# A change to a kernel

A Trainium2 kernel in raw Bass. Each change is traced through the code before it is run; then its result is given, and at the end why.

## The inputs

From the reference program:

~~~python
kernel_name = 'mk_gnn_preln_d2_gnn_r16_4d0414'
~~~

The reference program's inputs, by name, type and shape:

~~~text
x: float32 [6250, 128]
src: int32 [200000]
dst: int32 [200000]
L0_gnn_ln1_w: float32 [128]
L0_gnn_ln1_b: float32 [128]
L0_gnn_W_att: float32 [128, 130]
L0_gnn_hr_w: float32 [130, 128]
L0_gnn_hr_b: float32 [128]
L0_gnn_in_w: float32 [128]
L0_gnn_in_b: float32 [128]
L0_gnn_w1: float32 [128, 512]
L0_gnn_b1: float32 [512]
L0_gnn_w2: float32 [512, 128]
L0_gnn_b2: float32 [128]
L1_gnn_W1: float32 [128, 128]
L1_gnn_b1: float32 [128]
L1_gnn_g1: float32 [128]
L1_gnn_be1: float32 [128]
L1_gnn_W2: float32 [128, 128]
L1_gnn_b2: float32 [128]
L1_gnn_g2: float32 [128]
L1_gnn_be2: float32 [128]
L1_gnn_W3: float32 [128, 128]
L1_gnn_b3: float32 [128]
~~~

## The kernel

This version passes the check below. Parts that the changes do not touch are left out, as marked.

~~~python
import concourse.bass as bass
from concourse import mybir
from concourse.alu_op_type import AluOpType as ALU
from contextlib import ExitStack
F32 = mybir.dt.float32
BF16 = mybir.dt.bfloat16
FP16 = mybir.dt.float16
I32 = mybir.dt.int32
ACT = mybir.ActivationFunctionType
AX = mybir.AxisListType
ds = bass.ds
P = 128
D = 128
N = 6250
E = 200000
NT = -(-N // P)
NP = NT * P
N_LAST = N - (NT - 1) * P
H, DH = 10, 13
HD = H * DH
# ... lines 21 to 24 left out
GE = GC * P
NG = -(-E // GE)
EP = NG * GE
EJ = EP // P
SUB = 32
NS = NP // SUB
HALF = 4
NA = SUB // HALF
NH = NP // HALF
SC = 2
SW = SC * P
STRIP = NT * SUB
KEYS = NT * HALF
KSTEP = 256
TC = 35
TW = TC * P
COARSE = 56
FRONT = 16
EX = -(-(E + TW) // (16 * P)) * 16 * P
EXJ = EX // P
NOWHERE = NP
TAB = NP + P
# ... lines 47 to 49 left out
UN = 4
GRP = 512
# ... lines 52 to 56 left out
WD = 64
MID = WD // 2
WA = HD + H + 1
# ... lines 60 to 65 stand in the diff
    dram = lambda name, shape, dt: nc.dram_tensor(name, shape, dt).ap()
    dst_pad = dram("dst_pad", (FRONT + EX + FRONT,), I32)
    src_pad = dram("src_pad", (EX,), I32)
    edge_key = dram("edge_key", (EX, 2), F32)
    ft_tab = dram("ft_tab", (TAB, HD), F32)
    row_tab = dram("row_tab", (NG, 4, 512), FP16)
    agg_tab = dram("agg_tab", (TAB, WA), F32)
    edge_score = dram("edge_score", (EX, H), F32)
    adj = dram("adj", (NS, P, STRIP), BF16)
# ... lines 75 to 78 left out
    with top:
        def sb(name, shape, dt, on=top):
            return on.enter_context(nc.sbuf_tensor(name, shape, dt))
        def pb(name, shape, dt, on):
            return on.enter_context(nc.psum_tensor(name, shape, dt))
        held = []
        def sem(name):
            held.append(nc.alloc_semaphore(name))
            return held[-1]
# ... lines 88 to 91 left out
        x_sb = sb("x_sb", [P, NT, D], F32)
        ident = sb("ident", [P, P], F32)
        ident_bf = sb("ident_bf", [P, P], BF16)
        ones = sb("ones", [P, P], F32)
        eps = sb("eps", [P, 1], F32)
# ... lines 97 to 101 left out
        irr_part = sb("irr_part", [1, 1], F32)
        irregular = sb("irregular", [1, 1], I32)
        g = dict(dst_pad=dst_pad, src_pad=src_pad, edge_key=edge_key, ft_tab=ft_tab, row_tab=row_tab,
                 agg_tab=agg_tab, edge_score=edge_score, adj=adj, hn_dram=hn_dram,
                 max_tab=max_tab, parts_tab=parts_tab, out=out, x_sb=x_sb, ident=ident, ident_bf=ident_bf, ones=ones,
                 eps=eps, dis_col=dis_col,
# ... lines 108 to 114 stand in the diff
            stage_over()
            attention(nc, t, sb, pb, sem, g)
            stage_over()
        g["hT"] = sb("hT", [D, NP], F32)
        with ExitStack() as mid:
            g["agg_sb"] = sb("agg_sb", [P, NT, HD], F32, mid)
            normalise(nc, t, sb, pb, sem, g)
# ... lines 122 to 127 left out
def settle(engine, steps_taken):
    engine.sem_inc(steps_taken, 1)
# ... lines 130 to 133 left out
class Chain:
    def __init__(self, engine, semaphore, base=0):
        self.engine, self.sem, self.n, self.base = engine, semaphore, 0, base
    def __call__(self, ins):
        self.n += 1
        ins.then_inc(self.sem, 1)
        self.engine.wait_ge(self.sem, self.base + self.n)
# ... lines 141 to 161 stand in the diff
        by_group = sb("by_group", [GH, 2, GE], I32, c)
        of_group_f = sb("of_group_f", [GH, 2, GE], F32, c)
        thr = sb("thr", [P, NH + 1], FP16, c)
# ... lines 165 to 168 left out
        bases = sb("bases", [1, NG], I32, c)
# ... lines 170 to 175 left out
        group_rows = sb("group_rows", [GH, 2, 4, 512], FP16, c)
        place = sb("place", [P, 1], F32, c)
# ... lines 178 to 183 stand in the diff
        filled = sem("filled")
        pads_out = sem("pads_out")
        lists_in = sem("lists_in")
        x_in = sem("x_in")
        keys_made = sem("keys_made")
        keys_out = sem("keys_out")
# ... lines 190 to 194 left out
        turned = sem("turned")
        turned_out = sem("turned_out")
        rows_made = sem("rows_made")
        rows_out = sem("rows_out")
# ... lines 199 to 204 stand in the diff
        block = c.enter_context(nc.Block())
        @block.gpsimd
        def _(pool):
            link = Chain(pool, pool_chain)
            nc.gpsimd.iota(row_no[:], [[0, 1]], base=0, channel_multiplier=1, allow_small_or_imprecise_dtypes=True)
            nc.gpsimd.iota(place[:], [[0, 1]], base=0, channel_multiplier=1, allow_small_or_imprecise_dtypes=True)
            nc.gpsimd.iota(thr[:], [[HALF, NH + 1]], base=0, channel_multiplier=0,
                           allow_small_or_imprecise_dtypes=True)
# ... lines 213 to 219 stand in the diff
            sp.wait_ge(filled, 1)
            for k in range(0, NT - 1, 8):
                sp.dma_start(x_sb[:, k:k + 8, :], t["x"][k * P:(k + 8) * P, :].rearrange("(b p) d -> p b d", p=P)
                             ).then_inc(x_in, 16)
            sp.dma_start(x_sb[0:N_LAST, NT - 1, :], t["x"][(NT - 1) * P:N, :]).then_inc(x_in, 16)
            sp.dma_start(dst_pad[FRONT:FRONT + E].rearrange("(a b) -> a b", a=16),
                         t["dst"].rearrange("(a b) -> a b", a=16)).then_inc(pads_out, 16)
            sp.dma_start(src_pad[0:E].rearrange("(a b) -> a b", a=16),
                         t["src"].rearrange("(a b) -> a b", a=16)).then_inc(pads_out, 16)
            tail = EX - E + FRONT
            sp.dma_start(dst_pad[FRONT + E:FRONT + EX + FRONT].rearrange("(a b) -> a b", a=16),
                         fill_no[:, 0:tail // 16]).then_inc(pads_out, 16)
            sp.dma_start(src_pad[E:EX].rearrange("(a b) -> a b", a=16),
# ... lines 233 to 242 stand in the diff
            sp.dma_start(nxt_s[:], dst_pad[FRONT + 1:FRONT + 1 + EP].rearrange("(p j) -> p j", p=P)
                         ).then_inc(lists_in, 16)
            sp.dma_start(lasts[0:1, NG - 1:NG], dst_pad[FRONT + E - 1:FRONT + E].rearrange("(a b) -> a b", a=1)
                         ).then_inc(lists_in, 16)
            with nc.allow_non_contiguous_dma(reason="first and last destination of every group"):
                of_group = dst_pad[FRONT:FRONT + EP].rearrange("(g e) -> e g", e=GE)
                sp.dma_start(lasts[0:1, 0:NG - 1], of_group[GE - 1:GE, 0:NG - 1]).then_inc(lists_in, 16)
                sp.dma_start(bases[0:1, :], of_group[0:1, :]).then_inc(lists_in, 16)
# ... lines 251 to 264 left out
        def _(dve):
# ... lines 266 to 291 left out
            nc.vector.tensor_copy(of_group_f[:], by_group[:]).then_inc(by_group_f, 1)
            nc.vector.memset(delta_f[:], 0.0)
# ... lines 294 to 301 stand in the diff
                    dve.wait_ge(below_used, j - BELOW + 1)
                nc.vector.tensor_scalar(below[:, j % BELOW, :], thr[:], coarse[:, j:j + 1], None, ALU.is_gt
                                        ).then_inc(below_made, 1)
# ... lines 305 to 315 stand in the diff
            def turned_to(table, n):
                h, c0 = n // 2, 4 * (n % 2)
                return table[:, h * GH:(h + 1) * GH, c0:c0 + 4].rearrange("p g c -> p c g")
            for n in range(4):
                dve.wait_ge(turned, n + 1)
                nc.vector.tensor_copy(turned_to(src_all, n), turned_bank(n)).then_inc(turned_out, 1)
# ... lines 322 to 335 left out
            dve.wait_ge(counts_summed, 1)
            for q, (t0, m) in enumerate(CQ):
# ... lines 338 to 345 stand in the diff
            link(nc.vector.tensor_tensor(strips, start_f[:, 1:NH + 1], start_f[:, 0:NH], ALU.subtract))
            link(nc.vector.tensor_tensor(spans, last_f[:], base_f[:], ALU.subtract))
            link(nc.vector.tensor_scalar(spans, spans, float(WD - 1), None, ALU.is_gt))
# ... lines 349 to 359 stand in the diff
            pe.wait_ge(spots_made, 1)
            nc.tensor.transpose(base_ps[0:5, 0:P], spot_cols[:], ident[:]).then_inc(spots_turned, 1)
# ... lines 362 to 371 left out
            for n in range(4):
# ... lines 373 to 375 left out
                for k in range(4):
                    last = nc.tensor.transpose(features["T_ps"][:, n % 2, k * GH:(k + 1) * GH],
                                               of_group_f[:, h, c0 + k:GE:GC], ident[0:GH, 0:GH])
                last.then_inc(turned, 1)
            pe.wait_ge(falls_made, 1)
# ... lines 381 to 386 stand in the diff
    link(last)
    settle(dve, tick)
    for b in range(BATCH):
        last = nc.vector.bn_aggr(ln["mv"][:, b, :], ln["st"][:, b, :])
# ... lines 391 to 393 left out
def node_features(nc, t, sb, pb, sem, g, ln_batch, c):
    x_sb, ident, eps, hn_dram, ft_tab = (g[k] for k in ("x_sb", "ident", "eps", "hn_dram", "ft_tab"))
# ... lines 396 to 439 left out
        def body(i, first, more):
            link = Chain(dve, second_chain, 5 * i)
            dve.wait_ge(h_done, i + 1)
            link(layer_norm_stats(nc, dve, link, b_, lambda b: h[:, b, :], tick))
            nc.vector.tensor_tensor(u[:], h[:], b_["mv"][:, :, 0:1].to_broadcast(wide), ALU.subtract).then_inc(var2, 1)
            if more:
                settle(dve, tick)
                x_link = x_stats(i + 1)
            dve.wait_ge(sd2, i + 1)
            dve.wait_ge(var2, i + 1)
            link(nc.vector.reciprocal(b_["rs"][:], b_["sd"][:]))
            link(nc.vector.tensor_tensor(u[:], u[:], b_["rs"][:].unsqueeze(2).to_broadcast(wide), ALU.mult))
            if more:
                x_scale(i + 1, x_link)
            if first:
                dve.wait_ge(w_in, 48)
            link(nc.vector.tensor_tensor(u[:], u[:], lnw[:].unsqueeze(1).to_broadcast(wide), ALU.mult))
            if not first:
                dve.wait_ge(hn_out, 16 * i)
            nc.vector.tensor_tensor(hn[:], u[:], lnb[:].unsqueeze(1).to_broadcast(wide), ALU.add).then_inc(hn_done, 1)
            dve.wait_ge(hnT_ps, i + 1)
            nc.vector.tensor_copy(hnT[:, 0:4, :].rearrange("f b p -> f (b p)"), T_ps[:, 0, :])
            nc.vector.tensor_copy(hnT[:, 4:7, :].rearrange("f b p -> f (b p)"), T_ps[:, 1, 0:384]).then_inc(hnT_sb, 1)
        x_scale(0, x_stats(0))
        batches(dve, body)
    def scalar(act):
        def rectify(i):
# ... lines 467 to 469 left out
            for b in range(BATCH):
                last = nc.scalar.activation(h[:, b, :], x_sb[:, ds(i * BATCH + b, 1), :], ACT.Relu,
                                            bias=a["nb"][:, b:b + 1], scale=a["rs"][:, b:b + 1])
            last.then_inc(h_done, 1)
        def body(i, first, more):
            act.wait_ge(var2, i + 1)
            nc.scalar.activation(b_["sd"][:], b_["mv"][:, :, 1], ACT.Sqrt, bias=eps[:]).then_inc(sd2, 1)
            if more:
                rectify(i + 1)
            act.wait_ge(ft_done, i + 1)
            if not first:
                act.wait_ge(ft_out, 16 * i)
            for q, n in ((0, 3), (1, 3), (2, 1)):
                last = nc.scalar.copy(ft[:, 3 * q:3 * q + n, :].rearrange("p b f -> p (b f)"), ft_ps[:, q, 0:n * HD])
            last.then_inc(ft_sb, 1)
        rectify(0)
        batches(act, body)
    def tensor(pe):
        pe.wait_ge(w_in, 48)
        def body(i, first):
            pe.wait_ge(hn_done, i + 1)
            for b in range(BATCH):
                last = nc.tensor.transpose(T_ps[:, b // 4, (b % 4) * P:(b % 4 + 1) * P], hn[:, b, :], ident[:])
            last.then_inc(hnT_ps, 1)
            pe.wait_ge(hnT_sb, i + 1)
            if not first:
                pe.wait_ge(ft_sb, i)
            for b in range(BATCH):
                last = nc.tensor.matmul(ft_ps[:, b // 3, (b % 3) * HD:(b % 3 + 1) * HD], hnT[:, b, :], w_att[:],
                                        start=True, stop=True)
            last.then_inc(ft_done, 1)
        rounds(pe, NB, body)
    def tensor_free(pe):
        pe.wait_ge(ft_sb, NB)
# ... lines 504 to 522 stand in the diff
        prod = sb("prod", [P, GC, HD], F32, c)
        score = sb("score", [P, 2, GC * H + 1], F32, c)
        most = sb("most", [1, 2], F32, c)
        signs = sb("signs", [1, 2], F32, c)
        shift = sb("shift", [P, 2, 2], F32, c)
        fade = sb("fade", [WD, 2, 2], F32, c)
# ... lines 529 to 538 stand in the diff
        strip = sb("strip", [P, 2, NT, NA, HALF], BF16, c)
        iota_ps = pb("iota_ps", [P, 512], F32, c)
# ... lines 541 to 543 left out
        agg_ps = pb("agg_ps", [WD, 512], F32, c)
        most_ps = pb("most_ps", [P, 512], F32, c)
# ... lines 546 to 563 stand in the diff
            def __init__(self, n, j, u):
                self.n, self.j, self.u, self.s = n, j, u, u % 2
            def at(self, d):
                u = self.u + d
                return Group(self.n + d, self.j + u // UN, u % UN)
            def exists(self):
                return not isinstance(self.n, int) or 0 <= self.n < NG
            def after(self, d):
                return not isinstance(self.n, int) or self.n >= d
            def column(self, table, width=1):
                return (table[:, width * self.n:width * (self.n + 1)] if isinstance(self.n, int) else
                        table[:, ds(width * self.n, width)])
        def steps(engine, body, ahead):
            for n in range(2 * UN):
                body(Group(n, n // UN, n % UN))
            with engine.Fori(2, NG // UN - 1) as j:
                for u in range(UN):
                    body(Group(j * UN + u, j, u))
            for n in range(NG - UN, NG + ahead):
                body(Group(n, n // UN, n % UN))
        @block.sync
        def _(sp):
            sp.wait_ge(consts, 4)
            def store(o, base):
                sp.wait_ge(res_done, o.n + 1)
                if o.after(1):
# ... lines 590 to 627 stand in the diff
        @block.gpsimd
        def _(pool):
            nc.gpsimd.iota(iota_sb[:, 0:KEYS], [[1, KEYS]], base=0, channel_multiplier=0,
# ... lines 631 to 639 stand in the diff
                    pool.wait_ge(terms_done, n - UN + 1)
                for k in range(GC):
# ... lines 642 to 645 left out
        def _(dve):
# ... lines 647 to 649 left out
            nc.vector.memset(rows[:], 1.0).then_inc(consts, 1)
            nc.vector.memset(fade[:], 1.0).then_inc(consts, 1)
            for s in range(2):
                nc.vector.memset(terms[:, s, :, WA - 1:WA], 1.0).then_inc(consts, 1)
            dve.wait_ge(iotas, 1)
# ... lines 655 to 678 stand in the diff
                if k.after(2):
                    dve.wait_ge(spread, k.n - 1)
                nc.vector.tensor_reduce(most[:, k.s:k.s + 1], most_ps[0:1, 0:P], AX.X, ALU.max).then_inc(most_done, 1)
            def products(k, c0, n):
                by_half = lambda a: a.rearrange("p (a c) f -> p a c f", a=2)[:, :, c0:c0 + n, :]
                nc.vector.tensor_tensor(by_half(prod[:]), ftd_ps[:, :, 0:n * HD].rearrange("p a (c f) -> p a c f", f=HD),
                                        by_half(fts[k.u][:]), ALU.mult).then_inc(prod_done, 1)
# ... lines 686 to 704 left out
            def last_products(k):
# ... lines 706 to 708 left out
                if k.after(2):
                    dve.wait_ge(exp_done, k.n - 1)
                nc.vector.tensor_reduce(score[:, k.s, 0:GC * H], prod[:].rearrange("p c (h d) -> p (c h) d", d=DH),
                                        AX.X, ALU.add).then_inc(score_done, 1)
                dve.wait_ge(score_done, k.n + 1)
                if k.after(2):
                    dve.wait_ge(turned, k.n - 1)
# ... lines 716 to 724 stand in the diff
                if two.exists():
                    highest(two)
                if k.exists():
                    for q in range(1, 4):
                        key_one_hots(k, q)
                if one.exists():
                    first_products(one)
                if two.exists():
                    weighted(two)
                    if two.after(1):
# ... lines 735 to 752 stand in the diff
                    act.wait_ge(adj_done, 4 * (k.n - 1))
                act.wait_ge(dist_l_done, k.n + 1)
                nc.scalar.activation(ohl[:, k.s, LD:NA * SC, :], dist_l[:], ACT.Relu, bias=1.0, scale=-1.0
                                     ).then_inc(ohl_done, 1)
            def destination_rows(k):
                act.wait_ge(near_done, k.n + 1)
                if k.after(UN):
                    act.wait_ge(ftd_done, 4 * (k.n - UN + 1))
# ... lines 761 to 767 left out
            def numerators(k):
# ... lines 769 to 773 left out
                nc.scalar.activation(terms[:, k.s, :, HD:HD + H],
                                     score[:, k.s, 0:GC * H].rearrange("p (c h) -> p c h", h=H), ACT.Exp,
                                     bias=shift[:, k.s, 0:1], scale=RS).then_inc(exp_done, 1)
                if k.after(1):
                    nc.scalar.activation(fade[:, k.s, 0:1], shift[0:WD, k.s, 0:1], ACT.Exp,
                                         bias=shift[0:WD, 1 - k.s, 1:2]).then_inc(fade_done, 1)
# ... lines 780 to 789 left out
            def body(k):
                one, two, three = k.at(1), k.at(-2), k.at(-3)
                if one.exists():
                    low_distances(one)
                if three.exists():
                    result(three)
                if k.exists():
                    if k.after(2):
                        act.wait_ge(strip_out[k.s], 16 * (k.j * (UN // 2) + k.u // 2))
                    copy_quarter(k, 0)
                if two.exists():
                    numerators(two)
                if k.exists():
                    copy_quarter(k, 1)
                if one.exists():
                    destination_rows(one)
                if k.exists():
                    copy_quarter(k, 2)
                if one.exists():
                    low_one_hots(one)
                if k.exists():
                    copy_quarter(k, 3)
                    act.wait_ge(strip_done, 4 * k.n + 4)
                    act.dma_start(adj[ds(k.n, 1)].rearrange("a p s -> (a p) s"),
                                  strip[:, k.s].rearrange("p t a d -> p (t a d)")).then_inc(strip_out[k.s], 16)
                if one.exists():
                    destination_columns(one)
            zero = Group(0, 0, 0)
# ... lines 818 to 823 left out
        def _(pe):
            def count(k, q):
# ... lines 826 to 830 left out
                for a in range(QS):
                    for m in range(SC):
                        n = q * QC + a * SC + m
                        last = nc.tensor.matmul(adj_ps[q % 2][:, a * KEYS:(a + 1) * KEYS], ohl[:, k.s, n, :],
# ... lines 835 to 841 stand in the diff
            def closeness(k):
                pe.wait_ge(ohdT_done, k.n + 1)
# ... lines 844 to 846 left out
                last.then_inc(close_done, 1)
            def destination_features(k, c0, n):
                for m in range(n):
                    for half in range(2):
                        at = slice(half * WD, (half + 1) * WD)
# ... lines 852 to 865 left out
            def broadcast_highest(k):
                pe.wait_ge(most_done, k.n + 1)
                if k.after(1):
                    pe.wait_ge(shift_done, k.n)
                nc.tensor.matmul(most_ps[:, P:P + 2], most[:, k.s:k.s + 1].to_broadcast([1, P]), signs[:],
                                 start=True, stop=True).then_inc(spread, 1)
            def turn_highest(k):
                pe.wait_ge(top_done, k.n + 1)
                if k.after(1):
# ... lines 875 to 889 stand in the diff
                if k.after(1):
                    pe.wait_ge(res_done, k.n)
# ... lines 892 to 906 left out
            def body(k):
                one, two, nxt = k.at(-1), k.at(-2), k.at(1)
                if k.exists():
                    count(k, 0)
                if two.exists():
                    broadcast_highest(two)
                if k.exists():
                    count(k, 1)
                if nxt.exists():
                    nearness(nxt)
                if k.exists():
                    count(k, 2)
                    count(k, 3)
                if one.exists():
                    last_features(one)
                if nxt.exists():
                    closeness(nxt)
                if two.exists():
# ... lines 925 to 932 stand in the diff
                    last_sum(two)
# ... lines 934 to 941 stand in the diff
def normalise(nc, t, sb, pb, sem, g):
    agg_tab, agg_sb, dis_col, ones, irr_part, irregular = (g[k] for k in (
        "agg_tab", "agg_sb", "dis_col", "ones", "irr_part", "irregular"))
    with ExitStack() as c:
# ... lines 946 to 956 left out
        def _(sp):
# ... lines 958 to 961 left out
        def _(dve):
# ... lines 963 to 972 left out
            low = odd[:, 0:NT * H].rearrange("p (t h) -> p t h", h=H)
# ... lines 974 to 992 left out
    src_pad, dst_pad, ft_tab, edge_score, max_tab, agg_sb, dis_col, ident, irregular = (g[k] for k in (
        "src_pad", "dst_pad", "ft_tab", "edge_score", "max_tab", "agg_sb", "dis_col", "ident", "irregular"))
# ... lines 995 to 1006 left out
        spread = sb("ga_spread", [P, 3, 4, P], F32, c)
# ... lines 1008 to 1010 left out
        most = sb("ga_most", [P, NT, H], F32, c)
        node_no = sb("ga_node_no", [P, NT], F32, c)
        tile_no = sb("ga_tile_no", [P, NT], F32, c)
        iota = sb("ga_iota", [P, P], F32, c)
        zero = sb("ga_zero", [P, H], F32, c)
# ... lines 1016 to 1164 left out
    agg_sb, hn_dram, x_sb, ident, ones, eps, hT = (g[k] for k in (
        "agg_sb", "hn_dram", "x_sb", "ident", "ones", "eps", "hT"))
# ... lines 1167 to 1212 left out
            def body(i, first):
                if not first:
                    sp.wait_ge(s["var"], i)
                    settle(sp, s["tick_sp"])
                sp.dma_start(hn[:], hn_dram[ds(i * BW, BW), :].rearrange("(b p) f -> p b f", p=P)).then_inc(s["hn_in"], 16)
# ... lines 1218 to 1441 left out
def convolutions(nc, t, sb, pb, sem, g):
    (adj, x_sb, ident, ident_bf, dis_col, eps, hT, out, src_pad, dst_pad, parts_tab, irregular) = (g[k] for k in (
        "adj", "x_sb", "ident", "ident_bf", "dis_col", "eps", "hT", "out", "src_pad", "dst_pad", "parts_tab",
        "irregular"))
    NCH = EP // P
    L = 4
# ... lines 1448 to 1452 left out
        bias = sb("cv_bias", [D, L], F32, c)
# ... lines 1454 to 1464 left out
        scale = sb("cv_scale", [D, 1], F32, c)
# ... lines 1466 to 1469 left out
        rows = sb("cv_rows", [P, 3, D], BF16, c)
# ... lines 1471 to 1473 left out
        iota = sb("cv_iota", [P, P], F32, c)
# ... lines 1475 to 1800 left out
~~~

## The check

Each version is built for the chip and then run in the instruction-level simulator with its race detector on. The run must end, and the outputs must be finite and agree with the reference within bounds. A version can fail by a data race, a semaphore race, a deadlock, NaN or inf, wrong values, a read of memory that it has not written, or a refusal by the build. The simulator fills memory that was never written with NaN and refuses most reads of bytes that still belong to an earlier tile.

## Change 1, to the kernel above

~~~diff
--- before.py
+++ after.py
@@ -60,6 +60,7 @@
 BACK = 7
 FAINT = 1.0e-26
 BELOW = 4
+BLOCKS = -(-NH // P)
 CQ = ((0, 393), (393, 392), (785, 392), (1177, 392))
 def gnn_program(nc, t):
     out = t["out"]
@@ -108,7 +109,9 @@
                  irr_part=irr_part, irregular=irregular)
         with ExitStack() as lists:
             g["src_all"] = sb("src_all", [P, NG, GC], I32, lists)
-            g["sched"] = sb("sched", [1, NG, NA + 4], I32, lists)
+            g["sched"] = sb("sched", [1, NG // UN, 2 * UN], I32, lists)
+            g["key_cols"] = sb("key_cols", [P, NG, NA, SC], F32, lists)
+            g["low_cols"] = sb("low_cols", [P, NG, NA, SC], F32, lists)
             g["shared"] = sb("shared", [WD, NG], F32, lists)
             g["spots"] = sb("spots", [5, P], FP16, lists)
             prelude(nc, t, sb, pb, sem, g, ln_batch)
@@ -141,21 +144,21 @@
 def prelude(nc, t, sb, pb, sem, g, ln_batch):
     dst_pad, src_pad, edge_key, ft_tab, row_tab, agg_tab = (g[k] for k in (
         "dst_pad", "src_pad", "edge_key", "ft_tab", "row_tab", "agg_tab"))
-    x_sb, ident, ident_bf, ones, eps, irr_part, src_all, sched, shared, spots = (
-        g[k] for k in ("x_sb", "ident", "ident_bf", "ones", "eps", "irr_part", "src_all", "sched", "shared", "spots"))
+    x_sb, ident, ident_bf, ones, eps, irr_part, src_all, sched, shared, spots, key_cols, low_cols = (
+        g[k] for k in ("x_sb", "ident", "ident_bf", "ones", "eps", "irr_part", "src_all", "sched", "shared", "spots",
+                       "key_cols", "low_cols"))
     with ExitStack() as c:
         fill_no = sb("fill_no", [16, 512], I32, c)
         fill_zero = sb("fill_zero", [16, 512], I32, c)
         fill_neg = sb("fill_neg", [1, FRONT], I32, c)
-        zero_f = sb("zero_f", [P, TAB // P // 2 * WA], F32, c)
+        zero_f = sb("zero_f", [P, TAB // P // 5 * WA], F32, c)
         dst_p = sb("dst_p", [P, EXJ], I32, c)
         src_p = sb("src_p", [P, EXJ], I32, c)
         dst_s = sb("dst_s", [P, EJ], I32, c)
-        hi = sb("hi", [P, EXJ], I32, c)
-        lo = sb("lo", [P, EXJ], I32, c)
         strip_of = sb("strip_of", [P, EXJ], I32, c)
         keys = sb("keys", [P, EXJ, 2], F32, c)
-        kf = sb("kf", [P, EXJ], F32, c)
+        hi = key_cols[:].rearrange("p n a c -> p (n a c)")[:, 0:EXJ].bitcast(I32)
+        kf = low_cols[:].rearrange("p n a c -> p (n a c)")[:, 0:EXJ]
         coarse = sb("coarse", [P, EJ // COARSE], F32, c)
         nxt_s = sb("nxt_s", [P, EJ], I32, c)
         falls = sb("falls", [P, EJ], F32, c)
@@ -178,6 +181,10 @@
         row_no = sb("row_no", [P, 1], F32, c)
         side = sb("side", [P, 2], F32, c)
         spot_cols = sb("spot_cols", [P, 5], F32, c)
+        strip_no = sb("strip_no", [P, P], F32, c)
+        start_at = sb("start_at", [P, BLOCKS], I32, c)
+        key_rows = sb("key_rows", [P, BELOW, SW, 2], F32, c)
+        keys_ps = pb("keys_ps", [P, 512], F32, c)
         cnt_ps = pb("cnt_ps", [P, 512], F32, c)
         base_ps = pb("base_ps", [P, 512], F32, c)
         pool_const = sem("pool_const")
@@ -199,6 +206,13 @@
         spots_made = sem("spots_made")
         spots_turned = sem("spots_turned")
         counts_summed = sem("counts_summed")
+        starts_made = sem("starts_made")
+        starts_turned = sem("starts_turned")
+        start_at_made = sem("start_at_made")
+        key_rows_in = [sem(f"key_rows_in{b}") for b in range(BLOCKS)]
+        keys_turned = sem("keys_turned")
+        key_cols_made = sem("key_cols_made")
+        low_cols_made = sem("low_cols_made")
         dve_chain = sem("prelude_dve_chain")
         pool_chain = sem("prelude_pool_chain")
         features = node_features(nc, t, sb, pb, sem, g, ln_batch, c)
@@ -213,7 +227,18 @@
             link(nc.gpsimd.memset(ident[:], 0.0))
             link(nc.gpsimd.affine_select(out=ident[:], in_=ident[:], compare_op=ALU.not_equal, fill=1.0,
                                          base=0, pattern=[[-1, P]], channel_multiplier=1))
+            nc.gpsimd.iota(strip_no[:], [[KSTEP, P]], base=0, channel_multiplier=0, allow_small_or_imprecise_dtypes=True)
             nc.gpsimd.tensor_copy(ident_bf[:], ident[:]).then_inc(pool_const, 1)
+            by_start = edge_key.rearrange("e (k o) -> (e k) o", o=1)
+            pool.wait_ge(start_at_made, 1)
+            pool.wait_ge(keys_out, 16)
+            for b in range(BLOCKS):
+                m = min(P, NH - b * P)
+                if b >= BELOW:
+                    pool.wait_ge(keys_turned, b - BELOW + 1)
+                nc.gpsimd.indirect_dma_start(key_rows[0:m, b % BELOW].rearrange("p e k -> p (e k)"), None, by_start,
+                                             bass.IndirectOffsetOnAxis(start_at[0:m, b:b + 1], 0)
+                                             ).then_inc(key_rows_in[b], 16)
         @block.sync
         def _(sp):
             features["weights"](sp)
@@ -233,10 +258,10 @@
                          fill_zero[:, 0:(EX - E) // 16]).then_inc(pads_out, 16)
             sp.dma_start(dst_pad[0:FRONT].rearrange("(a b) -> a b", a=1), fill_neg[:]).then_inc(pads_out, 16)
             sp.dma_start(ft_tab[NP:TAB, :], zero_f[:, 0:HD]).then_inc(pads_out, 16)
-            for k in range(2):
-                sp.dma_start(agg_tab.rearrange("(p b) w -> p b w", p=P)[:, k * (TAB // P // 2):(k + 1) * (TAB // P // 2), :]
+            for k in range(5):
+                sp.dma_start(agg_tab.rearrange("(p b) w -> p b w", p=P)[:, k * (TAB // P // 5):(k + 1) * (TAB // P // 5), :]
                              .rearrange("p b w -> p (b w)"), zero_f[:]).then_inc(pads_out, 16)
-            sp.wait_ge(pads_out, 8 * 16)
+            sp.wait_ge(pads_out, 11 * 16)
             sp.dma_start(dst_p[:], dst_pad[FRONT:FRONT + EX].rearrange("(p j) -> p j", p=P)).then_inc(lists_in, 16)
             sp.dma_start(src_p[:], src_pad.rearrange("(p j) -> p j", p=P)).then_inc(lists_in, 16)
             sp.dma_start(dst_s[:], dst_pad[FRONT:FRONT + EP].rearrange("(p j) -> p j", p=P)).then_inc(lists_in, 16)
@@ -294,8 +319,9 @@
             nc.vector.memset(sched[:], 0)
             link(nc.vector.tensor_copy(base_f[:], bases[:]))
             nc.vector.tensor_tensor(delta_f[:, 1:NG], base_f[:, 1:NG], base_f[:, 0:NG - 1], ALU.subtract)
-            nc.vector.tensor_copy(sched[:, :, NA], bases[:])
-            nc.vector.tensor_copy(sched[:, BACK:NG, NA + 1], bases[:, 0:NG - BACK])
+            nc.vector.tensor_copy(sched[:, :, 0:UN], bases[:].rearrange("o (j u) -> o j u", u=UN))
+            nc.vector.tensor_copy(sched[:, 2:, UN:], bases[:, 2 * UN - BACK:NG - BACK].rearrange("o (j u) -> o j u", u=UN))
+            nc.vector.tensor_copy(sched[:, 1, 2 * UN - 1:], bases[:, 0:1])
             link(nc.vector.tensor_copy(coarse[:], dst_s[:].rearrange("p (j c) -> p j c", c=COARSE)[:, :, 0]))
             for j in range(EJ // COARSE):
                 if j >= BELOW:
@@ -305,11 +331,11 @@
             link(nc.vector.tensor_tensor(falls[:], dst_s[:], nxt_s[:], ALU.is_gt))
             nc.vector.tensor_reduce(falls_n[:], falls[:], AX.X, ALU.add).then_inc(falls_made, 1)
             nc.vector.tensor_single_scalar(strip_of[:], dst_p[:], 2, ALU.logical_shift_right)
-            nc.vector.tensor_single_scalar(hi[:], src_p[:], 7, ALU.logical_shift_right)
-            link(nc.vector.tensor_scalar(lo[:], src_p[:], P - 1, None, ALU.bitwise_and))
-            link(nc.vector.scalar_tensor_tensor(kf[:], strip_of[:], float(KSTEP - HALF), dst_p[:], ALU.mult, ALU.add))
-            nc.vector.tensor_copy(keys[:, :, 1], lo[:])
-            nc.vector.scalar_tensor_tensor(keys[:, :, 0], hi[:], float(HALF), kf[:], ALU.mult, ALU.add
+            link(nc.vector.tensor_single_scalar(hi, src_p[:], 7, ALU.logical_shift_right))
+            link(nc.vector.tensor_scalar(src_p[:], src_p[:], P - 1, None, ALU.bitwise_and))
+            link(nc.vector.scalar_tensor_tensor(kf, strip_of[:], float(KSTEP - HALF), dst_p[:], ALU.mult, ALU.add))
+            nc.vector.tensor_copy(keys[:, :, 1], src_p[:])
+            nc.vector.scalar_tensor_tensor(keys[:, :, 0], hi, float(HALF), kf, ALU.mult, ALU.add
                                            ).then_inc(keys_made, 1)
             def turned_bank(n):
                 return features["T_ps"][:, n % 2, 0:4 * GH].rearrange("p (c g) -> p c g", c=4)
@@ -338,8 +364,7 @@
                 last = nc.vector.tensor_scalar(start_f[:, t0:t0 + m], features["ft_ps"][0:1, q, 0:m] if q < 3
                                                else cnt_ps[0:1, 0:m], -1.0, 0.0, ALU.add, ALU.max)
             link(last)
-            nc.vector.tensor_scalar(sched[:, :, 0:NA], start_f[:, 0:NH].rearrange("o (g a) -> o g a", a=NA), float(COARSE),
-                                    None, ALU.mult)
+            settle(dve, starts_made)
             nc.vector.tensor_scalar(shared[:], base_ps[0:WD, 0:NG], row_no[0:WD, :], None, ALU.is_equal)
             spans, strips = odd[:, 0:NG], odd[:, NG:NG + NH]
             nc.vector.tensor_copy(last_f[:], lasts[:])
@@ -349,11 +374,32 @@
             link(nc.vector.tensor_scalar(strips, strips, float(SW - COARSE) / COARSE, None, ALU.is_gt))
             link(nc.vector.tensor_reduce(irr_part[:], odd[:], AX.X, ALU.add))
             nc.vector.tensor_tensor(irr_part[:], irr_part[:], base_ps[0:1, NG:NG + 1], ALU.add)
+            dve.wait_ge(starts_turned, 1)
+            nc.vector.memset(start_at[:], 0)
+            nc.vector.tensor_scalar(start_at[:, 0:BLOCKS - 1], cnt_ps[:, 0:BLOCKS - 1], 2.0 * COARSE, None, ALU.mult)
+            nc.vector.tensor_scalar(start_at[0:NH % P, BLOCKS - 1:], cnt_ps[0:NH % P, BLOCKS - 1:BLOCKS], 2.0 * COARSE, None,
+                                    ALU.mult).then_inc(start_at_made, 1)
+            for b in range(BLOCKS):
+                m = min(P, NH - b * P)
+                to = key_cols[:, b * P // NA:(b * P + m) // NA].rearrange("p g a c -> p c (g a)")
+                turned_keys = keys_ps[:, 0:SC * m].rearrange("p (c n) -> p c n", c=SC)
+                dve.wait_ge(keys_turned, b + 1)
+                if not b:
+                    dve.wait_ge(keys_made, 1)
+                nc.vector.scalar_tensor_tensor(to, turned_keys, -float(KSTEP * P * b),
+                                               strip_no[:, 0:m].unsqueeze(1).to_broadcast([P, SC, m]), ALU.add, ALU.subtract
+                                               ).then_inc(key_cols_made, 1)
         @block.scalar
         def _(act):
             act.wait_ge(filled, 1)
             act.wait_ge(x_in, 16 * 7)
             features["scalar"](act)
+            for b in range(BLOCKS):
+                m = min(P, NH - b * P)
+                to = low_cols[:, b * P // NA:(b * P + m) // NA].rearrange("p g a c -> p c (g a)")
+                act.wait_ge(key_cols_made, b + 1)
+                nc.scalar.copy(to, keys_ps[:, SC * m:2 * SC * m].rearrange("p (c n) -> p c n", c=SC)
+                               ).then_inc(low_cols_made, 1)
         @block.tensor
         def _(pe):
             pe.wait_ge(pool_const, 1)
@@ -381,6 +427,23 @@
             nc.tensor.matmul(base_ps[:, 0:NG], ones[0:1, :], delta_f[:], start=True, stop=True)
             nc.tensor.matmul(base_ps[:, NG:NG + 1], ones[:], falls_n[:], start=True, stop=True
                              ).then_inc(counts_summed, 1)
+            pe.wait_ge(starts_made, 1)
+            for b in range(BLOCKS):
+                m = min(P, NH - b * P)
+                last = nc.tensor.matmul(cnt_ps[0:m, b:b + 1], start_f[0:1, b * P:b * P + m], ones[0:1, 0:1],
+                                        start=True, stop=True)
+            last.then_inc(starts_turned, 1)
+            for b in range(BLOCKS):
+                m = min(P, NH - b * P)
+                pe.wait_ge(key_rows_in[b], 16)
+                if b:
+                    pe.wait_ge(low_cols_made, b)
+                for f in range(2):
+                    for k in range(SC):
+                        at = (f * SC + k) * m
+                        last = nc.tensor.transpose(keys_ps[:, at:at + m], key_rows[0:m, b % BELOW, k * P:(k + 1) * P, f],
+                                                   ident[0:m, 0:m])
+                last.then_inc(keys_turned, 1)
 def layer_norm_stats(nc, dve, link, ln, rows, tick):
     for b in range(BATCH):
         last = nc.vector.bn_stats(ln["st"][:, b, :], rows(b))
@@ -504,19 +567,17 @@
     return dict(weights=weights, sync=sync, vector=vector, scalar=scalar, tensor=tensor, tensor_free=tensor_free,
                 ft_ps=ft_ps, T_ps=T_ps)
 def attention(nc, t, sb, pb, sem, g):
-    edge_key, ft_tab, row_tab, agg_tab, adj, sched, src_all, shared, ident, spots = (g[k] for k in (
-        "edge_key", "ft_tab", "row_tab", "agg_tab", "adj", "sched", "src_all", "shared", "ident", "spots"))
+    ft_tab, row_tab, agg_tab, adj, sched, src_all, shared, ident, spots, key_cols, low_cols = (g[k] for k in (
+        "ft_tab", "row_tab", "agg_tab", "adj", "sched", "src_all", "shared", "ident", "spots", "key_cols", "low_cols"))
     LD = 6
     QS = 2
     QC = QS * SC
     HC = GC // 2
     RS = float(DH) ** -0.5
-    EK = 256
     with ExitStack() as c:
         win = sb("win", [P, UN, HD], F32, c)
         rows = sb("rows", [5, UN, 512], FP16, c)
-        ek = sb("ek", [NA * SC, UN, P, 2], F32, c)
-        low = sb("low", [P, 2, NA * SC], F32, c)
+        low = sb("low", [P, 2, NA * SC - LD], F32, c)
         fts = [sb(f"fts{u}", [P, GC, HD], F32, c) for u in range(UN)]
         ohdT = sb("ohdT", [P, UN, 512], F32, c)
         oh = sb("oh", [P, UN, HC, 2, WD], F32, c)
@@ -529,10 +590,8 @@
         move = sb("move", [WD, 2, 2], F32, c)
         terms = sb("terms", [P, 2, GC, WA], F32, c)
         res = sb("res", [WD, UN, WA], F32, c)
-        kk = sb("kk", [P, 2, NA * SC], F32, c)
         iota_sb = sb("iota_sb", [P, KEYS + P], F32, c)
         lo_iota = sb("lo_iota", [P, P], FP16, c)
-        strip_no = sb("strip_no", [P, NH], F32, c)
         ohk = sb("ohk", [P, 2, NA * SC, KEYS], BF16, c)
         ohl = sb("ohl", [P, 2, NA * SC, P], BF16, c)
         dist_l = sb("dist_l", [P, NA * SC - LD, P], BF16, c)
@@ -546,18 +605,17 @@
         iotas = sem("iotas")
         consts = sem("consts")
         win_in = [sem(f"win_in{u}") for u in range(UN)]
-        rows_in = [sem(f"rows_in{u}") for u in range(UN)]
-        ek_in = [sem(f"ek_in{u}") for u in range(UN)]
+        rows_in = [sem(f"rows_in{h}") for h in range(2)]
         gathered = [sem(f"gathered{u}") for u in range(UN)]
         strip_out = [sem(f"strip_out{u}") for u in range(2)]
         (agg_out, keys_done, dist_l_done, ohl_done, adj_done, strip_done, near_done, ohdT_done, close_done,
          oh_done, ftd_done, prod_done, score_done, top_done, turned, most_done, spread, shift_done, exp_done,
-         fade_done, moves_done, ek_turned, prepared, terms_done, agg_done, res_done, tick_sp,
+         fade_done, moves_done, lows_done, terms_done, agg_done, res_done, tick_sp,
          tick_pe) = (
             sem("at_" + s) for s in (
                 "agg_out", "keys_done", "dist_l_done", "ohl_done", "adj_done", "strip_done", "near_done",
                 "ohdT_done", "close_done", "oh_done", "ftd_done", "prod_done", "score_done", "top_done",
-                "turned", "most_done", "spread", "shift_done", "exp_done", "fade_done", "moves_done", "ek_turned", "prepared", "terms_done",
+                "turned", "most_done", "spread", "shift_done", "exp_done", "fade_done", "moves_done", "lows_done", "terms_done",
                 "agg_done", "res_done", "tick_sp", "tick_pe"))
         block = c.enter_context(nc.Block())
         class Group:
@@ -590,38 +648,36 @@
                     settle(sp, tick_sp)
                     sp.wait_ge(agg_out, 16 * o.n)
                 sp.dma_start(agg_tab[ds(base, WD), :], res[:, o.u, :]).then_inc(agg_out, 16)
-            def body(k):
-                line = sched[:, k.n, :] if isinstance(k.n, int) else sched[:, ds(k.n, 1), :].rearrange("a n w -> a (n w)")
-                _, at = nc.values_load_multi_w_load_instructions(
-                    line[:, 0:NA], engines=[mybir.EngineType.SP], min_val=0, max_val=E,
-                    skip_runtime_bounds_check_because="counts of edges, at most E")
+            def four(j):
+                line = sched[:, j, :] if isinstance(j, int) else sched[:, ds(j, 1), :].rearrange("a n w -> a (n w)")
                 _, base = nc.values_load_multi_w_load_instructions(
-                    line[:, NA:NA + 2], engines=[mybir.EngineType.SP], min_val=0, max_val=NP,
+                    line, engines=[mybir.EngineType.SP], min_val=0, max_val=NP,
                     skip_runtime_bounds_check_because="node numbers, at most NP")
-                old = k.at(-UN)
-                if old.exists():
-                    settle(sp, tick_sp)
-                    sp.wait_ge(ftd_done, 4 * old.n + 4)
-                    settle(sp, tick_sp)
-                sp.dma_start(win[:, k.u, :], ft_tab[ds(base[0], WD), :].unsqueeze(0).to_broadcast([2, WD, HD])
-                             ).then_inc(win_in[k.u], 16)
-                if old.exists():
-                    sp.wait_ge(close_done, old.n + 1)
-                    settle(sp, tick_sp)
-                sp.dma_start(rows[0:4, k.u, :], row_tab[k.n] if isinstance(k.n, int) else
-                             row_tab[ds(k.n, 1)].rearrange("a r e -> (a r) e")).then_inc(rows_in[k.u], 16)
-                if old.exists():
-                    sp.wait_ge(ek_turned, old.n + 1)
-                    settle(sp, tick_sp)
-                for a in range(NA):
-                    sp.dma_start(ek[SC * a:SC * (a + 1), k.u].rearrange("c p k -> c (p k)"),
-                                 edge_key[ds(at[a], SW), :].rearrange("(c p) k -> c (p k)", c=SC)).then_inc(ek_in[k.u], 16)
-                done = k.at(-BACK)
-                if done.exists():
-                    store(done, base[1])
-            steps(sp, body, 0)
+                for u in range(UN):
+                    k = Group(j * UN + u, j, u)
+                    if u % 2 == 0:
+                        if not isinstance(j, int) or j:
+                            settle(sp, tick_sp)
+                            sp.wait_ge(close_done, k.n - UN + 2)
+                            settle(sp, tick_sp)
+                        pair = row_tab[k.n:k.n + 2] if isinstance(j, int) else row_tab[ds(k.n, 2)]
+                        sp.dma_start(rows[0:4, u:u + 2, :], pair.rearrange("g r e -> r g e")).then_inc(rows_in[u // 2], 16)
+                    old = k.at(-UN)
+                    if old.exists():
+                        settle(sp, tick_sp)
+                        sp.wait_ge(ftd_done, 4 * old.n + 4)
+                        settle(sp, tick_sp)
+                    sp.dma_start(win[:, u, :], ft_tab[ds(base[u], WD), :].unsqueeze(0).to_broadcast([2, WD, HD])
+                                 ).then_inc(win_in[u], 16)
+                    done = k.at(-BACK)
+                    if done.exists():
+                        store(done, base[UN + u])
+            for j in range(2):
+                four(j)
+            with sp.Fori(2, NG // UN) as j:
+                four(j)
             for n in range(NG - BACK, NG):
-                store(Group(n, n // UN, n % UN), sp.value_load(sched[0:1, n, NA:NA + 1], min_val=0, max_val=NP))
+                store(Group(n, n // UN, n % UN), sp.value_load(sched[0:1, n // UN, n % UN:n % UN + 1], min_val=0, max_val=NP))
             sp.wait_ge(agg_out, 16 * NG)
             for u in range(2):
                 sp.wait_ge(strip_out[u], 16 * (NG // 2))
@@ -631,9 +687,8 @@
                            allow_small_or_imprecise_dtypes=True)
             nc.gpsimd.iota(iota_sb[:, KEYS:KEYS + P], [[1, P]], base=0, channel_multiplier=0,
                            allow_small_or_imprecise_dtypes=True)
-            nc.gpsimd.iota(lo_iota[:], [[1, P]], base=0, channel_multiplier=0, allow_small_or_imprecise_dtypes=True)
-            nc.gpsimd.iota(strip_no[:], [[KSTEP, NH]], base=0, channel_multiplier=0,
-                           allow_small_or_imprecise_dtypes=True).then_inc(iotas, 1)
+            nc.gpsimd.iota(lo_iota[:], [[1, P]], base=0, channel_multiplier=0, allow_small_or_imprecise_dtypes=True
+                           ).then_inc(iotas, 1)
             for n in range(NG):
                 u = n % UN
                 if n >= UN:
@@ -655,24 +710,18 @@
             nc.vector.tensor_copy(iota_ps[:, 0:KEYS + P], iota_sb[:]).then_inc(consts, 1)
             dve.wait_ge(consts, 8)
             key_no, lo_no = iota_ps[:, 0:KEYS], iota_ps[:, KEYS:KEYS + P]
-            def prepare(k):
-                dve.wait_ge(ek_turned, k.n + 1)
-                nc.vector.tensor_tensor(kk[:, k.s, :].rearrange("p (a c) -> p a c", c=SC),
-                                        most_ps[:, EK:EK + NA * SC].rearrange("p (a c) -> p a c", c=SC),
-                                        k.column(strip_no, NA).unsqueeze(2).to_broadcast([P, NA, SC]), ALU.subtract)
-                if k.after(2):
-                    dve.wait_ge(dist_l_done, k.n - 1)
-                nc.vector.tensor_copy(low[:, k.s, :], most_ps[:, EK + NA * SC:EK + 2 * NA * SC]).then_inc(prepared, 1)
+            def columns(table, k):
+                return (table[:, k.n] if isinstance(k.n, int) else table[:, ds(k.n, 1)].rearrange("p n a c -> p (n a) c")
+                        ).rearrange("p a c -> p (a c)")
             def low_one_hots(k):
-                dve.wait_ge(prepared, k.n + 1)
                 if k.after(2):
                     dve.wait_ge(adj_done, 4 * (k.n - 1))
                 nc.vector.tensor_tensor(ohl[:, k.s, 0:LD, :], lo_no.unsqueeze(1).to_broadcast([P, LD, P]),
-                                        low[:, k.s, 0:LD].unsqueeze(2).to_broadcast([P, LD, P]), ALU.is_equal)
+                                        columns(low_cols, k)[:, 0:LD].unsqueeze(2).to_broadcast([P, LD, P]), ALU.is_equal)
             def key_one_hots(k, q):
                 at = slice(q * QC, (q + 1) * QC)
                 nc.vector.tensor_tensor(ohk[:, k.s, at, :], key_no.unsqueeze(1).to_broadcast([P, QC, KEYS]),
-                                        kk[:, k.s, at].unsqueeze(2).to_broadcast([P, QC, KEYS]), ALU.is_equal
+                                        columns(key_cols, k)[:, at].unsqueeze(2).to_broadcast([P, QC, KEYS]), ALU.is_equal
                                         ).then_inc(keys_done, 1)
             def highest(k):
                 dve.wait_ge(turned, k.n + 1)
@@ -716,9 +765,7 @@
                 nc.vector.tensor_reduce(score[:, 1 - k.s, GC * H:GC * H + 1],
                                         score[:, k.s, :], AX.X, ALU.max).then_inc(top_done, 1)
             def body(k):
-                one, two, nxt = k.at(-1), k.at(-2), k.at(1)
-                if nxt.exists():
-                    prepare(nxt)
+                one, two = k.at(-1), k.at(-2)
                 if k.exists():
                     low_one_hots(k)
                     key_one_hots(k, 0)
@@ -735,18 +782,21 @@
                         fade_boundary(two)
                 if one.exists():
                     last_products(one)
-            prepare(Group(0, 0, 0))
             steps(dve, body, 2)
         @block.scalar
         def _(act):
             act.wait_ge(iotas, 1)
             def low_distances(k):
-                act.wait_ge(prepared, k.n + 1)
+                own = (low_cols[:, k.n, :, :].rearrange("p a c -> p (a c)") if isinstance(k.n, int) else
+                       low_cols[:, ds(k.n, 1)].rearrange("p n a c -> p (n a c)"))
+                if k.after(2):
+                    act.wait_ge(dist_l_done, k.n - 1)
+                nc.scalar.copy(low[:, k.s, :], own[:, LD:NA * SC]).then_inc(lows_done, 1)
                 if k.after(1):
                     act.wait_ge(ohl_done, k.n)
-                for n in range(LD, NA * SC):
-                    last = nc.scalar.activation(dist_l[:, n - LD, :], lo_iota[:], ACT.Abs, bias=low[:, k.s, n:n + 1],
-                                                scale=-1.0)
+                act.wait_ge(lows_done, k.n + 1)
+                for n in range(NA * SC - LD):
+                    last = nc.scalar.activation(dist_l[:, n, :], lo_iota[:], ACT.Abs, bias=low[:, k.s, n:n + 1], scale=-1.0)
                 last.then_inc(dist_l_done, 1)
             def low_one_hots(k):
                 if k.after(2):
@@ -835,7 +885,7 @@
                                                 ohk[:, k.s, n, :], start=(m == 0), stop=(m == SC - 1))
                 last.then_inc(adj_done, 1)
             def nearness(k):
-                pe.wait_ge(rows_in[k.u], 16 * (k.j + 1))
+                pe.wait_ge(rows_in[k.u // 2], 16 * (k.j + 1))
                 if k.after(1):
                     pe.wait_ge(oh_done, k.n)
                 nc.tensor.matmul(near_ps[:], spots[:], rows[:, k.u, :], start=True, stop=True).then_inc(near_done, 1)
@@ -875,15 +925,6 @@
                     pe.wait_ge(shift_done, k.n)
                 nc.tensor.matmul(most_ps[0:1, 0:P], score[:, 1 - k.s, GC * H:GC * H + 1], ident[:],
                                  start=True, stop=True).then_inc(turned, 1)
-            def turn_keys(k):
-                pe.wait_ge(ek_in[k.u], 16 * NA * (k.j + 1))
-                if k.after(1):
-                    pe.wait_ge(prepared, k.n)
-                settle(pe, tick_pe)
-                for f in range(2):
-                    last = nc.tensor.transpose(most_ps[:, EK + f * NA * SC:EK + (f + 1) * NA * SC], ek[:, k.u, :, f],
-                                               ident[0:NA * SC, 0:NA * SC])
-                last.then_inc(ek_turned, 1)
             def sums(k):
                 pe.wait_ge(terms_done, k.n + 1)
                 pe.wait_ge(oh_done, k.n + 1)
@@ -925,8 +966,6 @@
                     sums(two)
                 if one.exists():
                     turn_highest(one)
-                if k.at(2).exists():
-                    turn_keys(k.at(2))
                 if two.exists():
                     if two.after(1):
                         carried(two)
@@ -934,8 +973,6 @@
                 if k.exists():
                     first_features(k)
             zero = Group(0, 0, 0)
-            turn_keys(zero)
-            turn_keys(zero.at(1))
             nearness(zero)
             closeness(zero)
             steps(pe, body, 2)
~~~

### Trace

1. Hunks in order.
- `BLOCKS` = ceil(NH/P).
- `sched` becomes [1, NG//UN, 2*UN]; `key_cols` and `low_cols` are added to `lists`.
- Prelude: `hi` and `kf` become views of those tables, `lo` goes, and `zero_f` shrinks.
- Prelude adds `strip_no`, `start_at`, `key_rows`, one PSUM bank `keys_ps`, and semaphores.
- Pool: `strip_no` iota and 13 indirect DMAs. SP: five `agg_tab` stores.
- DVE: new `sched` fill, in-place `src_p`, `start_at`, `key_cols`. ACT: `low_cols`. PE: start columns and key transposes.
- Attention: `ek`, `kk`, `strip_no`, `prepare` and `turn_keys` go; SP loads four groups per register load, with `rows_in` per pair; `low` is filled by ACT.

2. Constants. NT=49, NP=6272, NH=1568, NS=196, NA=8. The old `(g a)` split of NH gives NG=196, so GC=8, GE=1024, EP=200704, EX=204800, EXJ=1600. BLOCKS=13, and the last block has m=32. Each table has 196·16=3136 columns, so the 1600-column views fit. TAB/P=50, so five parts of 10 cover `agg_tab`. `pads_out`: six other stores plus five is 11, which matches `11 * 16`.

3. Space. Prelude per partition: removed 19200 (`hi`, `lo`, `kf`), 8460 (`zero_f`) and 7840 (`sched`); added 25088, 8192, 512 and 52. It shrinks. Attention's named buffers with the resident ones come to roughly 147 KB, under the 208 KiB the Trainium skill gives. PSUM in the prelude: `T_ps` two banks, `ft_ps` three, `cnt_ps`, `base_ps` and `keys_ps`, eight in all. Eight banks exist. The allocation lines of the features are left out; their indexing shows five banks.

4. Aliased views. `link(... hi, src_p ...)` completes before `src_p` is overwritten in place; that `&` is linked before `kf`, which is linked before the two writes of `keys`. Does `key_cols` overwrite `hi` too soon? Its first write follows `dve.wait_ge(keys_made, 1)`, on the last reader of `hi` and `kf`. ACT writes `low_cols` only after `key_cols_made`. Both close. No later printed line needs the old `src_p`.

5. Starts. `link(last)` then `settle(dve, starts_made)`: `start_f` is complete. PE writes `cnt_ps[0:m, b:b+1]`, 13 columns. Each starts its own group and none accumulates, so clearing bits in the bank loses no data. DVE read `cnt_ps` before `starts_made`, so there is no bank conflict. The largest start is about 3583·112=401296 elements; 512 more stays below 409600.

6. `start_at`. `memset(start_at[:], 0)` is followed at once by two `tensor_scalar` writes over the same bytes, with no wait. Is that a write-after-write race? The Trainium skill calls the VectorE queue strict FIFO, and its measured stale case is a read after a write on the same engine. Nothing reads `start_at` between these instructions, and all three start at partition 0. The only consumer is Pool after `start_at_made`, on the last of the three. On the engine, later writes follow earlier ones; whether the detector wants a wait here no printed line settles. The earlier fills of `delta_f` and `sched` do have a link between memset and overwrite. The question remains as a risk.

7. Gather. Pool waits `keys_out` 16 and `start_at_made`. The DMA that raises `keys_out` is left out. The view `(e k) o` has row width 1, so an index of 2·edge is a flat element offset; each output row takes 512 elements, which is 256 edges × 2. Rows [0:m] of column b are all written, 32 in the last block. Slot b%4 is reused at b=4 after `keys_turned` 1, meaning block 0 has been read. Each DMA has its own semaphore, so 16 is exact. How the builder treats a destination row wider than the source row is not printed.

8. Turning. Block 0: PE writes four 128-column pieces of `keys_ps`, 512 floats, one bank. DVE waits `keys_turned` 1 and reads the first 256 columns; ACT waits `key_cols_made` 1 and reads the rest; PE block 1 waits `low_cols_made` 1. Every use of the bank is serial. The middle block 6 uses the same counts shifted, and block 12 writes 128 columns and fills groups 192 to 195. Value: key − 32768·b − 256·n equals the old key − 256·strip. `strip_no` is ordered before DVE through `pool_const`, which PE awaits before `starts_turned`. Operands are legal: fp32 transposes, and one PSUM plus one SBUF input for DVE. PE, Pool, DVE and ACT wait only on earlier blocks or on an earlier stage of the same block, so there is no cycle.

9. The last `low_cols_made`, 13, has no waiter in the prelude. Its bytes serve groups 192 to 195, after `stage_over()`. That body is left out. The old prelude likewise ended DVE with an `irr_part` write that carries no increment; the stage end likely covers such a tail.

10. `sched`. Group 4j+u needs base n and base n−7. j=2, u=0 takes `bases[1]`, as `2 * UN - BACK` gives; the end at 189 makes 188=47·4 values. j=1, u=3 is group 7 and takes `bases[0]`. The last in-loop store is group 188; the tail stores 189 to 195 from `sched[0, n//4, n%4]`. The memset is separated from these copies by the linked `base_f` copy.

11. SP. j=0 loads both pairs with no wait. At j=1, u=0, n=4: `close_done` ≥2 covers groups 0 and 1, the two slots overwritten. At u=2, n=6: ≥4 covers groups 2 and 3. `rows_in[h]` gains 16 per j, matching `16 * (k.j + 1)`. Could the pair wait deadlock? At n=4j+2, closeness(4j−1) runs in PE body 4j−2, whose rows were loaded one j earlier and whose `win` slots are in place. That body's sums use group 4j−4, whose `res` slot needs the store of 4j−8, issued at step 4j−1. No wait points forward. At j=48 the same holds.

12. Removed waits. Does `most_ps` keep its order without `turn_keys`? turn_highest(k) waits `top_done` and `shift_done` k, so the previous spread has been read; broadcast_highest waits `most_done`, raised by DVE's read. PE never writes while DVE reads in the printed lines. Key one-hots still follow `adj_done` in `low_one_hots`. `consts` still counts 8.

13. ACT `low`. Slot k%2 is rewritten after `dist_l_done` ≥ k−1, which covers group k−2. The copy's `lows_done` is awaited before the biases are read. Columns LD..15 are ten, matching the shape of `low` and `dist_l`. DVE reads the same table at 0:6.

14. Weighing. No certain fault was found. The riskiest points are the unlinked memset of `start_at`, with in-order writes and no read between, and the flat-offset gather, whose bytes stay in bounds and follow `keys_out`. The aliased tables close at `dve.wait_ge(keys_made, 1)`. The forecast is a pass, with a data race on `start_at` as the main alternative.

Verdict before the run: it passes the check (chance of passing: 62 in 100).

### Result

The version failed with a data race.

~~~text
RaceCondition: Single-core race (core 0)
WRITE(start_at) without proper synchronization with prior op WRITE(start_at) which is DVE instruction #348, but this WRITE is only synchronized with DVE instructions through #346.
Prior Instruction I-576 : DVE Memset wait:S[starts_turned]>=1 out=[dt.int32@start_at_set:[[13, 128], [1, 13]]] mode=Const constant=0 
Current Instruction I-577 : DVE TensorScalarPtr out=[dt.int32@start_at_set:[[13, 128], [1, 12]]] in=[dt.float32@cnt_ps_set:[[512, 128], [1, 12]], 112] op0=AluOpType.mult reverse0=False op1=AluOpType.bypass reverse1=False apply_transpose=False is_tensor_scalar_addr=False is_scalar_tensor_tensor=False is_tensor_tensor_scan=False negate_second_output=False 
~~~

## Trying a fix

Step 6 of the trace found this fault. I-576 is `nc.vector.memset(start_at[:], 0)`, DVE #348; I-577 is the 12-column `tensor_scalar` over its bytes, synchronised with DVE only through #346. Queue order does not satisfy the detector; a completed wait must separate the writes.

~~~diff
--- before.py
+++ after.py
@@ -376,5 +376,5 @@
             nc.vector.tensor_tensor(irr_part[:], irr_part[:], base_ps[0:1, NG:NG + 1], ALU.add)
             dve.wait_ge(starts_turned, 1)
-            nc.vector.memset(start_at[:], 0)
+            link(nc.vector.memset(start_at[:], 0))
             nc.vector.tensor_scalar(start_at[:, 0:BLOCKS - 1], cnt_ps[:, 0:BLOCKS - 1], 2.0 * COARSE, None, ALU.mult)
             nc.vector.tensor_scalar(start_at[0:NH % P, BLOCKS - 1:], cnt_ps[0:NH % P, BLOCKS - 1:BLOCKS], 2.0 * COARSE, None,
~~~

The link makes DVE wait for the memset before either `tensor_scalar`. Those two write disjoint bytes, so one wait covers both. The chain counts itself, as in the `link` calls above, and DVE awaits only its own finished instruction, so no cycle arises. No space is added. The race ended the run before the indirect gather, with its 512-element rows, and the new attention schedule; a second fault may hide there. Chance of passing: 76 in 100.

The patched version passed the check.

The pass confirms that the link closes the race and that no second fault hid behind it in the simulator; the version was not run on a chip. The patch cures the fault and keeps the whole change. It gives up the back-to-back issue of the memset and the write after it. Removing the memset would also serve, since the printed gather reads only entries that the two `tensor_scalar` calls write. No other printed line shows the same slip.

## Why change 1 failed

The rule comes from the message: two overlapping writes of the Vector engine need a completion wait or an explicit drain between them, and program order is not enough for the check. Before the change there was no `start_at`, so no earlier wait was lost; the fault came in with the new lines. The wait on `starts_turned` stands before the memset, so it does not order the memset against the write after it.

For a chip the matter is unclear. The Trainium skill calls the VectorE queue strict FIFO and measures stale same-engine reads after writes, which is a different case.

The trace in hindsight. Step 6 found the exact pair and asked the right question, then left it open: "whether the detector wants a wait here no printed line settles". It leaned on queue order and on the absence of a read between, neither of which shows that the first write has completed. Printed code pointed the other way: `class Chain` makes DVE wait on its own increment, and the trace itself noted that the `delta_f` and `sched` memsets have a link before their overwrite. Those fills are the same memset-then-overwrite shape on one engine, so the missing link was visible before the run. Step 14 then ranked it only as the main alternative to a pass.

Step 14 also named the flat-offset gather as a risk; the patched version keeps it unchanged, and it passed in the simulator.

To carry over. When a change to a raw Bass kernel makes the Vector engine write the same bytes twice, as with a memset and an overwrite, look between the two writes for a wait on a completion increment of the first, or of a later Vector instruction that stands before the second; queue order and the lack of a reader do not satisfy the race detector.
